# A change to a kernel

A Trainium2 kernel in Tile for eight cores. Each change is traced through the code before it is run; then its result is given, and at the end why.

## The inputs

From the reference program:

~~~python
kernel_name = 'mk_rec_standalone_d1_rec_r8_cb001e'
_drawn_inputs = setup_float32
def setup_float32(seed: int=0):
    np.random.seed(seed)
    _w = jnp.asarray
    def _rec_inputs():
        import jax
        import jax.numpy as jnp
        _rk = jax.random.key(0)
        r_inputs = -0.000849101 + 1.0004 * jax.random.normal(jax.random.fold_in(_rk, 1), (512, 39, 16), jnp.float32)
        return r_inputs
    r_inputs = _rec_inputs()
    def _L0_rec_setup():
        import jax, jax.numpy as jnp
        import numpy as np
        B, F0, D = (256, 39, 16)
        LAYER_SIZES = [128, 128, 128]
        key = jax.random.key(0)
        ks = jax.random.split(key, 1 + 2 * len(LAYER_SIZES))
        inputs = jax.random.normal(ks[0], (B, F0, D), dtype=jnp.float32)
        out = {'inputs': inputs}
        field_nums = [F0]
        for i, size in enumerate(LAYER_SIZES):
            fk = field_nums[-1]
            fan_in = F0 * fk
            scale = np.sqrt(2.0 / (fan_in + size)).astype(np.float32)
            out[f'w{i}'] = jax.random.normal(ks[1 + 2 * i], (F0, fk, size), dtype=jnp.float32) * scale
            out[f'b{i}'] = jnp.zeros((size,), dtype=jnp.float32)
            field_nums.append(size // 2)
        return out
    _L0_rec_all = _L0_rec_setup()
    _L0_rec_in = {k: v for k, v in _L0_rec_all.items() if k in ('w0', 'w1', 'w2', 'b0', 'b1', 'b2')}
    del _L0_rec_all
    return {'r_inputs': r_inputs, 'L0_rec_w0': _L0_rec_in['w0'], 'L0_rec_w1': _L0_rec_in['w1'], 'L0_rec_w2': _L0_rec_in['w2'], 'L0_rec_b0': _L0_rec_in['b0'], 'L0_rec_b1': _L0_rec_in['b1'], 'L0_rec_b2': _L0_rec_in['b2']}
def setup_float32(seed=0):
    import zlib
    import numpy as np
    out = dict(_drawn_inputs(seed))
    spreads = {'L0_rec_b0': (0.0, 0.1), 'L0_rec_b1': (0.0, 0.1), 'L0_rec_b2': (0.0, 0.1)}
    factors = {}
    for name, (base, spread) in spreads.items():
        noise = np.random.default_rng([zlib.crc32(name.encode()), seed]).standard_normal(out[name].shape)
        drawn = base * np.exp(spread * noise) if base else spread * noise
        out[name] = jnp.asarray(drawn.astype(out[name].dtype))
    for name, factor in factors.items():
        out[name] = (out[name] * factor).astype(out[name].dtype)
    return out
def setup_inputs():
    return {k: jnp.asarray(v).astype(jnp.bfloat16) for k, v in setup_float32(0).items()}
~~~

## The kernel

This version passes the check below.

~~~python
import concourse.bass as bass
import ml_dtypes
import numpy as np
from concourse import mybir
BF = mybir.dt.bfloat16
F32 = mybir.dt.float32
ALU = mybir.AluOpType
ACTF = mybir.ActivationFunctionType
AX = mybir.AxisListType
EQ = ALU.is_equal
BLOC = 64
NC = 4
NB = BLOC // NC
N = NB * 16
H = BLOC // 2
FIELDS = [list(range(a, a + 15, 2)) for a in (0, 1, 16, 17)] + [list(range(31, 39))]
XA, XB, XP, GG = 0, 2, 7, 9
def input_shard_spec():
    return {"r_inputs": (("core_a", "core_b", "hbm"), None, None)}
def tables():
    tab = np.zeros((49, 11, 128), np.float32)
    spare = [(i, list(range(i, 7))[a:a + 2]) for i in range(7) for a in range(0, 7 - i, 2)]
    for kl in range(16):
        i, js = spare[kl]
        for h8 in range(8):
            p = 8 * kl + h8
            for g in range(2):
                tab[2 * kl + g, XA + g, p] = 1
                if h8:
                    tab[2 * kl + g, XP + g, p] = 1
                elif g < len(js):
                    j = js[g]
                    tab[32 + j, XP + g, p] = 1
                    tab[7 * i + j, GG + g, p] = 1
                    tab[7 * j + i, GG + g, p] = 1
            for t in range(5):
                tab[FIELDS[t][h8] if t < 4 or h8 else 32 + i, XB + t, p] = 1
    return tab.astype(ml_dtypes.bfloat16)
def kernel(tc, ins, outs):
    nc = tc.nc
    x, out = ins["r_inputs"], outs[0]
    w0, w1, w2 = ins["L0_rec_w0"], ins["L0_rec_w1"], ins["L0_rec_w2"]
    bs = [ins["L0_rec_b0"], ins["L0_rec_b1"], ins["L0_rec_b2"]]
    tab_d = nc.inline_tensor(tables())
    with tc.sbuf_pool(name="c", bufs=1) as cp, tc.sbuf_pool(name="zp", bufs=12) as zp, \
            tc.tile_pool(name="dr", bufs=1, space=bass.MemoryType.DRAM) as dr, \
            tc.tile_pool(name="pz", bufs=2, space=bass.MemoryType.PSUM) as pz, \
            tc.tile_pool(name="pb", bufs=4, space=bass.MemoryType.PSUM) as pb, \
            tc.tile_pool(name="ps", bufs=1, space=bass.MemoryType.PSUM) as ps, \
            tc.manual_schedule():
        x0 = cp.tile([39, BLOC, 16], BF, name="x0")
        tab = cp.tile([49, 11, 128], BF, name="tab")
        xs = dr.tile([39, H * 16], BF, name="xs")
        w0s = cp.tile([128, 5, 2, 128], BF, name="w0s")
        wT = cp.tile([128, 4, 128], BF, name="wT")
        w0c = cp.tile([49, 128], BF, name="w0c")
        w4 = cp.tile([128, 2, 128], BF, name="w4")
        bb = cp.tile([128, 3], BF, name="bb")
        bias = cp.tile([128, 3], F32, name="bias")
        wl = [cp.tile([128, 5, 4, 128], BF, name=f"wl{i}") for i in range(2)]
        xb = cp.tile([128, 2, 5, 2 * N], BF, name="xb")
        xa = cp.tile([128, 2, 2, 2 * N], BF, name="xa")
        xp = cp.tile([128, 2, 2, 2 * N], BF, name="xp")
        r = [cp.tile([128, BLOC, 16], BF, name=f"r{i}") for i in range(3)]
        xk = [cp.tile([128, 4, BLOC * 16], BF, name=f"xk{i}") for i in range(2)]
        S = [cp.tile([128, BLOC], BF, name=f"S{i}") for i in range(3)]
        one = cp.tile([128, 1], BF, name="one")
        warm = cp.tile([128, 512], BF, name="warm")
        ident = cp.tile([128, 128], BF, name="ident")
        idm = cp.tile([128, 16, 8], BF, name="idm")
        mask = cp.tile([128, 1], F32, name="mask")
        pre = cp.tile([1, 1], BF, name="pre")
        x0f = x0[:].rearrange("p b d -> p (b d)")
        idmf = idm[:].rearrange("p k h -> p (k h)")
        def cols(c):
            return slice(c * N, (c + 1) * N)
        def at(tile, s, c):
            return tile[:, c // 2, s, (c % 2) * N:(c % 2 + 1) * N]
        def fields(w, t):
            f = FIELDS[t]
            return w[f[0]:f[-1] + 1:f[1] - f[0]]
        def ldx(eng, lo, hi):
            eng.dma_start(out=x0[:, lo:hi], in_=x[lo:hi].rearrange("b h d -> h b d"))
        def ldw0(eng, t):
            if t in (1, 3):
                eng.dma_start(out=w0s[:, t, 1], in_=fields(w0, t)[:, 1:32:2, :].rearrange("h k s -> k h s"))
            else:
                eng.dma_start(out=w0s[:, t].rearrange("p g s -> p (g s)"),
                              in_=fields(w0, t)[:, 0:32, :].rearrange("h (k g) s -> k h (g s)", g=2))
        def ldwT(eng, i):
            if i < 2:
                eng.dma_start(out=wT[:, i], in_=w0[1:32:2, 16 * i:16 * i + 15:2, :])
            else:
                eng.dma_start(out=wT[:, i], in_=w0[i - 2:32:2, 31:39, :])
        def ldw(eng, i, t):
            eng.dma_start(out=wl[i][:, t].rearrange("p g s -> p (g s)"),
                          in_=fields((w1, w2)[i], t).rearrange("h (k g) s -> k h (g s)", g=4))
        nc.vector.memset(one[:], 1.0)
        nc.vector.memset(warm[:], 0.0)
        ldx(nc.sync, 0, NB)
        nc.sync.dma_start(out=tab[:], in_=tab_d[:])
        nc.sync.dma_start(out=xs[:].rearrange("h (b d) -> h b d", d=16), in_=x[H:].rearrange("b h d -> h b d"))
        ldx(nc.sync, NB, H)
        for t in range(4):
            ldw0(nc.sync, t)
        nc.gpsimd.affine_select(out=ident[:], in_=one[:].to_broadcast([128, 128]), pattern=[[-1, 128]], base=0,
                                channel_multiplier=1, compare_op=EQ, fill=0.0)
        ldwT(nc.gpsimd, 0)
        ldwT(nc.gpsimd, 1)
        nc.gpsimd.tensor_copy(idm[:], ident[:].rearrange("p (k h) -> p k h", h=8))
        nc.gpsimd.memset(idm[:, :, 0], 0.0)
        ldw0(nc.gpsimd, 4)
        ldwT(nc.gpsimd, 2)
        ldwT(nc.gpsimd, 3)
        nc.gpsimd.dma_start(out=w0c[:], in_=w0[32:39, 32:39, :])
        for i in range(3):
            nc.gpsimd.dma_start(out=bb[:, i:i + 1], in_=bs[i][:].rearrange("(s o) -> s o", o=1))
        nc.vector.memset(S[0][0:64], 0.0)
        nc.vector.memset(S[1][0:64], 0.0)
        nc.scalar.activation(pre[:], one[0:1, :], ACTF.Relu)
        pw = ps.tile([128, 512], F32, name="s")
        for _ in range(4):
            nc.tensor.matmul(pw[:], warm[:, 0:128], warm[:], start=True, stop=True)
        def rep(us, q, dst, copy):
            w = q.stop - q.start
            p = pb.tile([128, 512], F32, name="pb")
            for i, u in enumerate(us):
                nc.tensor.matmul(p[:, i * w:(i + 1) * w], tab[0:39, u], x0f[:, q], start=True, stop=True)
            copy(dst, p[:, 0:len(us) * w] if len(us) == 1 else p[:].rearrange("p (u n) -> p u n", u=len(us)))
        act, dve = nc.scalar.copy, nc.vector.tensor_copy
        def rep_xa(c, copy):
            rep((XA, XA + 1), cols(c), at(xa, slice(0, 2), c), copy)
        def rep_xb(c, t, copy):
            rep((XB + t, XB + t + 2), cols(c), at(xb, slice(t, t + 3, 2), c), copy)
        def rep_xp(c, copy):
            rep((XP, XP + 1), cols(c), at(xp, slice(0, 2), c), copy)
        def rep_x4(c, copy):
            rep((XB + 4,), cols(c), at(xb, 4, c), copy)
        def mult(eng, dst, a, b):
            eng.tensor_tensor(dst, a, b, op=ALU.mult)
        def prod0(c, part, eng):
            if part == 0:
                zt = zp.tile([128, 2, 2, N], BF, name="zt")
                mult(eng, zt[:], at(xb, slice(0, 3, 2), c).unsqueeze(2).to_broadcast([128, 2, 2, N]),
                     at(xa, slice(0, 2), c).unsqueeze(1).to_broadcast([128, 2, 2, N]))
                return [(w0s[:, 2 * i, g], zt[:, i, g]) for i in range(2) for g in range(2)]
            zt = zp.tile([128, 2, N], BF, name="zs")
            if part == 1:
                mult(eng, zt[:], at(xb, slice(1, 4, 2), c), at(xa, slice(1, 2), c).to_broadcast([128, 2, N]))
                return [(w0s[:, 2 * i + 1, 1], zt[:, i]) for i in range(2)]
            mult(eng, zt[:], at(xb, slice(4, 5), c).to_broadcast([128, 2, N]), at(xp, slice(0, 2), c))
            return [(w4[:, g], zt[:, g]) for g in range(2)]
        def prod(li, c, t, eng):
            q = cols(c)
            zt = zp.tile([128, 4, N], BF, name="zt")
            mult(eng, zt[:], at(xb, slice(t, t + 1), c).to_broadcast([128, 4, N]), xk[li - 1][:, :, q])
            return [(wl[li - 1][:, t, g], zt[:, g]) for g in range(4)]
        def mm(z, pairs, first=False, last=False):
            for i, (w, m) in enumerate(pairs):
                nc.tensor.matmul(z[:], w, m, start=first and i == 0, stop=last and i == len(pairs) - 1)
        def relu(z, li, c):
            nc.scalar.activation(r[li][:, c * NB:(c + 1) * NB].rearrange("p b d -> p (b d)"), z[:], ACTF.Relu, bias=bias[:, li:li + 1])
        def spread(li, c, engs):
            rf = r[li][:].rearrange("p b d -> p (b d)")
            for g in range(4):
                engs[g].dma_start(out=xk[li][:, g, cols(c)], in_=rf[g:64:4, cols(c)].unsqueeze(1).to_broadcast([16, 8, N]))
        def zero():
            return pz.tile([128, N], F32, name="z")
        def dsum(li, c):
            lo = 64 if li < 2 else 0
            with nc.allow_low_precision("f32 sum of 16, rounded once to the output type"):
                nc.vector.tensor_reduce(S[li][lo:128, c * NB:(c + 1) * NB], r[li][lo:128, c * NB:(c + 1) * NB], AX.X, ALU.add)
        def asum(li, b):
            nc.scalar.activation(r[li][64:128, b], r[li][64:128, b], ACTF.Relu, accum_out=S[li][64:128, b:b + 1])
        SP4 = [nc.sync] * 4
        rep_xa(0, dve)
        rep_xb(0, 0, act)
        rep_xb(0, 1, act)
        rep_xp(0, act)
        rep_x4(0, act)
        a0 = prod0(0, 0, nc.vector)
        nc.vector.tensor_tensor(w0s[:, 0:3:2, 1], w0s[:, 0:3:2, 1], wT[:, 0:2], op=ALU.add)
        a1 = prod0(0, 1, nc.vector)
        a2 = prod0(0, 2, nc.vector)
        rep_xa(1, dve)
        z0 = zero()
        mm(z0, a0, first=True)
        rep_xb(1, 0, act)
        mm(z0, a1)
        rep_xb(1, 1, act)
        p4 = ps.tile([128, 512], F32, name="s")
        nc.tensor.matmul(p4[:, 0:256], idmf, w0s[:, 4].rearrange("p g s -> p (g s)"), start=True, stop=False)
        nc.tensor.matmul(p4[:, 0:256], idmf, wT[:, 2:4].rearrange("p g s -> p (g s)"), start=False, stop=False)
        for g in range(2):
            nc.tensor.matmul(p4[:, 128 * g:128 * g + 128], tab[0:49, GG + g], w0c[:], start=False, stop=g == 1)
        act(w4[:].rearrange("p g s -> p (g s)"), p4[:, 0:256])
        nc.gpsimd.tensor_copy(bias[:], bb[:])
        mm(z0, a2, last=True)
        rep_xp(1, act)
        relu(z0, 0, 0)
        rep_x4(1, act)
        nc.sync.dma_start(out=xa[:, 1].rearrange("p g n -> p (g n)"), in_=xs[0:32].rearrange("(k g) n -> k (g n)", g=2).unsqueeze(1).to_broadcast([16, 8, 4 * N]))
        nc.sync.dma_start(out=x0f[:, 2 * N:], in_=xs[:])
        for a in range(2):
            nc.sync.dma_start(out=xb[:, 1, 2 * a:2 * a + 2].rearrange("p g n -> p (g n)"), in_=xs[16 * a:16 * a + 16].rearrange("(h q) n -> h (q n)", q=2).unsqueeze(0).to_broadcast([16, 8, 4 * N]))
        spread(0, 0, [nc.sync, nc.sync, nc.gpsimd, nc.gpsimd])
        for t in range(5):
            ldw((nc.sync, nc.gpsimd)[t % 2], 0, t)
        b0 = prod0(1, 0, nc.vector)
        b1 = prod0(1, 1, nc.vector)
        b2 = prod0(1, 2, nc.vector)
        z1 = zero()
        mm(z1, b0, first=True)
        mm(z1, b1)
        mm(z1, b2, last=True)
        relu(z1, 0, 1)
        spread(0, 1, SP4)
        h = slice(2 * N, 4 * N)
        for u, dst in ((XP, xp[:, 1, 0]), (XP + 1, xp[:, 1, 1]), (XB + 4, xb[:, 1, 4])):
            rep((u,), h, dst, act)
        with nc.allow_low_precision("0/1"):
            nc.vector.tensor_reduce(mask[:], idmf, AX.X, ALU.max)
        dsum(0, 0)
        for c in (2, 3):
            z = zero()
            a = prod0(c, 0, nc.vector)
            b = prod0(c, 1, nc.vector)
            d = prod0(c, 2, nc.gpsimd)
            mm(z, a, first=True)
            mm(z, b)
            mm(z, d, last=True)
            relu(z, 0, c)
            spread(0, c, SP4)
        for i in range(2):
            if i:
                for t in range(5):
                    ldw(nc.sync, 1, t)
        sums = [(0, b) for b in range(16, 64)] + [(1, b) for b in range(0, 64)]
        done = 0
        mine = [cp.tile([BLOC, 128], BF, name=f"mine{i}") for i in range(3)]
        every = [cp.tile([BLOC, 8, 128], BF, name=f"every{i}") for i in range(3)]
        orow = out[:, :].rearrange("(r b) s -> b r s", r=8)
        def send(i, n, rows, c0):
            act(mine[i][0:n], tp[0:n, 0:128])
            with tc.collective(replica_groups=[list(range(8))], shared_outs=[every[i][0:n]], sems=1) as cc:
                (recv,) = cc.sems
                inc = cc.remote_dma_broadcast_einops(every[i][0:n], mine[i][0:n], remote_sem=recv, repeat="R p f -> S p R f")
                cc.wait_inc(recv, inc, acquire=[every[i][0:n]])
            nc.sync.dma_start(out=orow[rows, :, c0:c0 + 128], in_=every[i][0:n])
        for li in (1, 2):
            for c in range(NC):
                z = zero()
                ts = [0, 1, 2, 3, 4]
                ps_ = {}
                for t in ts:
                    if c == 0 and t == 4:
                        nc.vector.tensor_scalar(wl[li - 1][:, 4], wl[li - 1][:, 4], mask[:], None, op0=ALU.mult)
                    ps_[t] = prod(li, c, t, nc.gpsimd if t == 3 else nc.vector)
                order = [0, 1, 2, 4, 3]
                for n, t in enumerate(order):
                    mm(z, ps_[t], first=n == 0, last=n == 4)
                relu(z, li, c)
                if li == 1:
                    spread(1, c, SP4)
                    if c == 3:
                        dsum(0, 1)
                else:
                    dsum(2, c)
                if li == 1 and c < 3:
                    dsum(0, c + 1)
                if li == 2:
                    dsum(1, c)
                    if c == 3:
                        pass
        tp = ps.tile([128, 512], F32, name="s")
        for i in range(2):
            nc.tensor.matmul(tp[0:64, 64 * i:64 * i + 64], S[i][:], ident[:, 64:128], start=True, stop=True)
        send(0, 64, slice(0, 64), 0)
        tp = ps.tile([128, 512], F32, name="s")
        nc.tensor.matmul(tp[0:64, 0:128], S[2][:], ident[:], start=True, stop=True)
        send(2, 64, slice(0, 64), 128)
~~~

## The check

Each version is built for the chip and then run in the instruction-level simulator with its race detector on. The run must end, and the outputs must be finite and agree with the reference within bounds. A version can fail by a data race, a semaphore race, a deadlock, NaN or inf, wrong values, a read of memory that it has not written, or a refusal by the build. The simulator fills memory that was never written with NaN and refuses most reads of bytes that still belong to an earlier tile. Tile gives a tile its slot at its first write; tiles of one tag take their slots in the order in which the code first writes them, while other ready work may be reordered; a deadlock over slots is found when the kernel is built. The race detector takes semaphore waits and drains, with what follows from them, as order. Queue order serves between TensorE's matmuls and transposes, except in the row-tile case below; on another engine it does not order a compute instruction's write after an earlier compute instruction's read, whatever the distance. It also counts as data races, when nothing orders them, two engines on one PSUM bank and 32-partition quadrant, reads included; two matmuls from different row tiles of one tiling mode into one bank and quadrant; and two Pool instructions in which different Q7 cores both read or both write the same 16 partitions, the cores being counted from each operand's start partition. A wait on an engine's compute instruction covers its earlier compute instructions. Most reads of SBUF or PSUM bytes last written under another tensor's name are refused, padding included.

## Change 1, to the kernel above

~~~diff
--- before.py
+++ after.py
@@ -45,7 +45,7 @@
     with tc.sbuf_pool(name="c", bufs=1) as cp, tc.sbuf_pool(name="zp", bufs=12) as zp, \
             tc.tile_pool(name="dr", bufs=1, space=bass.MemoryType.DRAM) as dr, \
             tc.tile_pool(name="pz", bufs=2, space=bass.MemoryType.PSUM) as pz, \
-            tc.tile_pool(name="pb", bufs=4, space=bass.MemoryType.PSUM) as pb, \
+            tc.tile_pool(name="pb", bufs=5, space=bass.MemoryType.PSUM) as pb, \
             tc.tile_pool(name="ps", bufs=1, space=bass.MemoryType.PSUM) as ps, \
             tc.manual_schedule():
         x0 = cp.tile([39, BLOC, 16], BF, name="x0")
@@ -62,10 +62,9 @@
         xa = cp.tile([128, 2, 2, 2 * N], BF, name="xa")
         xp = cp.tile([128, 2, 2, 2 * N], BF, name="xp")
         r = [cp.tile([128, BLOC, 16], BF, name=f"r{i}") for i in range(3)]
-        xk = [cp.tile([128, 4, BLOC * 16], BF, name=f"xk{i}") for i in range(2)]
+        xk = [cp.tile([128, NC, 4, N], BF, name=f"xk{i}") for i in range(2)]
         S = [cp.tile([128, BLOC], BF, name=f"S{i}") for i in range(3)]
         one = cp.tile([128, 1], BF, name="one")
-        warm = cp.tile([128, 512], BF, name="warm")
         ident = cp.tile([128, 128], BF, name="ident")
         idm = cp.tile([128, 16, 8], BF, name="idm")
         mask = cp.tile([128, 1], F32, name="mask")
@@ -96,31 +95,33 @@
             eng.dma_start(out=wl[i][:, t].rearrange("p g s -> p (g s)"),
                           in_=fields((w1, w2)[i], t).rearrange("h (k g) s -> k h (g s)", g=4))
         nc.vector.memset(one[:], 1.0)
-        nc.vector.memset(warm[:], 0.0)
         ldx(nc.sync, 0, NB)
         nc.sync.dma_start(out=tab[:], in_=tab_d[:])
         nc.sync.dma_start(out=xs[:].rearrange("h (b d) -> h b d", d=16), in_=x[H:].rearrange("b h d -> h b d"))
         ldx(nc.sync, NB, H)
-        for t in range(4):
+        for t in (0, 2, 1, 3):
             ldw0(nc.sync, t)
-        nc.gpsimd.affine_select(out=ident[:], in_=one[:].to_broadcast([128, 128]), pattern=[[-1, 128]], base=0,
-                                channel_multiplier=1, compare_op=EQ, fill=0.0)
         ldwT(nc.gpsimd, 0)
         ldwT(nc.gpsimd, 1)
-        nc.gpsimd.tensor_copy(idm[:], ident[:].rearrange("p (k h) -> p k h", h=8))
-        nc.gpsimd.memset(idm[:, :, 0], 0.0)
         ldw0(nc.gpsimd, 4)
         ldwT(nc.gpsimd, 2)
         ldwT(nc.gpsimd, 3)
+        def ldbias(i):
+            nc.gpsimd.dma_start(out=bb[:, i:i + 1], in_=bs[i][:].rearrange("(s o) -> s o", o=1))
         nc.gpsimd.dma_start(out=w0c[:], in_=w0[32:39, 32:39, :])
-        for i in range(3):
-            nc.gpsimd.dma_start(out=bb[:, i:i + 1], in_=bs[i][:].rearrange("(s o) -> s o", o=1))
+        ldbias(0)
+        nc.gpsimd.affine_select(out=ident[:], in_=one[:].to_broadcast([128, 128]), pattern=[[-1, 128]], base=0,
+                                channel_multiplier=1, compare_op=EQ, fill=0.0)
+        nc.gpsimd.tensor_copy(idm[:], ident[:].rearrange("p (k h) -> p k h", h=8))
+        nc.gpsimd.memset(idm[:, :, 0], 0.0)
         nc.vector.memset(S[0][0:64], 0.0)
         nc.vector.memset(S[1][0:64], 0.0)
         nc.scalar.activation(pre[:], one[0:1, :], ACTF.Relu)
-        pw = ps.tile([128, 512], F32, name="s")
-        for _ in range(4):
-            nc.tensor.matmul(pw[:], warm[:, 0:128], warm[:], start=True, stop=True)
+        def busy(n):
+            pw = ps.tile([128, 512], F32, name="s")
+            for _ in range(n):
+                nc.tensor.matmul(pw[:], one[:].to_broadcast([128, 128]), one[:].to_broadcast([128, 512]), start=True, stop=True)
+        busy(6)
         def rep(us, q, dst, copy):
             w = q.stop - q.start
             p = pb.tile([128, 512], F32, name="pb")
@@ -153,7 +154,7 @@
         def prod(li, c, t, eng):
             q = cols(c)
             zt = zp.tile([128, 4, N], BF, name="zt")
-            mult(eng, zt[:], at(xb, slice(t, t + 1), c).to_broadcast([128, 4, N]), xk[li - 1][:, :, q])
+            mult(eng, zt[:], at(xb, slice(t, t + 1), c).to_broadcast([128, 4, N]), xk[li - 1][:, c])
             return [(wl[li - 1][:, t, g], zt[:, g]) for g in range(4)]
         def mm(z, pairs, first=False, last=False):
             for i, (w, m) in enumerate(pairs):
@@ -163,7 +164,14 @@
         def spread(li, c, engs):
             rf = r[li][:].rearrange("p b d -> p (b d)")
             for g in range(4):
-                engs[g].dma_start(out=xk[li][:, g, cols(c)], in_=rf[g:64:4, cols(c)].unsqueeze(1).to_broadcast([16, 8, N]))
+                engs[g].dma_start(out=xk[li][:, c, g], in_=rf[g:64:4, cols(c)].unsqueeze(1).to_broadcast([16, 8, N]))
+        def spread_out(li, c):
+            scr = dr.tile([64, N], BF, name=f"scr{li}{c}")
+            nc.scalar.dma_start(out=scr[:], in_=r[li][0:64, c * NB:(c + 1) * NB].rearrange("p b d -> p (b d)"))
+            return scr
+        def spread_in(li, c, scr):
+            nc.sync.dma_start(out=xk[li][:, c].rearrange("p g n -> p (g n)"),
+                              in_=scr[:].rearrange("(k g) n -> k (g n)", g=4).unsqueeze(1).to_broadcast([16, 8, 4 * N]))
         def zero():
             return pz.tile([128, N], F32, name="z")
         def dsum(li, c):
@@ -171,8 +179,8 @@
             with nc.allow_low_precision("f32 sum of 16, rounded once to the output type"):
                 nc.vector.tensor_reduce(S[li][lo:128, c * NB:(c + 1) * NB], r[li][lo:128, c * NB:(c + 1) * NB], AX.X, ALU.add)
         def asum(li, b):
-            nc.scalar.activation(r[li][64:128, b], r[li][64:128, b], ACTF.Relu, accum_out=S[li][64:128, b:b + 1])
-        SP4 = [nc.sync] * 4
+            with nc.allow_low_precision("f32 sum of 16, rounded once to the output type"):
+                nc.scalar.activation(r[li][64:128, b], r[li][64:128, b], ACTF.Relu, accum_out=S[li][64:128, b:b + 1])
         rep_xa(0, dve)
         rep_xb(0, 0, act)
         rep_xb(0, 1, act)
@@ -183,9 +191,9 @@
         a1 = prod0(0, 1, nc.vector)
         a2 = prod0(0, 2, nc.vector)
         rep_xa(1, dve)
+        rep_xb(1, 0, act)
         z0 = zero()
         mm(z0, a0, first=True)
-        rep_xb(1, 0, act)
         mm(z0, a1)
         rep_xb(1, 1, act)
         p4 = ps.tile([128, 512], F32, name="s")
@@ -194,30 +202,33 @@
         for g in range(2):
             nc.tensor.matmul(p4[:, 128 * g:128 * g + 128], tab[0:49, GG + g], w0c[:], start=False, stop=g == 1)
         act(w4[:].rearrange("p g s -> p (g s)"), p4[:, 0:256])
-        nc.gpsimd.tensor_copy(bias[:], bb[:])
+        nc.gpsimd.tensor_copy(bias[:, 0:1], bb[:, 0:1])
         mm(z0, a2, last=True)
+        relu(z0, 0, 0)
         rep_xp(1, act)
-        relu(z0, 0, 0)
         rep_x4(1, act)
         nc.sync.dma_start(out=xa[:, 1].rearrange("p g n -> p (g n)"), in_=xs[0:32].rearrange("(k g) n -> k (g n)", g=2).unsqueeze(1).to_broadcast([16, 8, 4 * N]))
         nc.sync.dma_start(out=x0f[:, 2 * N:], in_=xs[:])
         for a in range(2):
             nc.sync.dma_start(out=xb[:, 1, 2 * a:2 * a + 2].rearrange("p g n -> p (g n)"), in_=xs[16 * a:16 * a + 16].rearrange("(h q) n -> h (q n)", q=2).unsqueeze(0).to_broadcast([16, 8, 4 * N]))
         spread(0, 0, [nc.sync, nc.sync, nc.gpsimd, nc.gpsimd])
+        ldbias(1)
+        ldbias(2)
         for t in range(5):
-            ldw((nc.sync, nc.gpsimd)[t % 2], 0, t)
+            ldw((nc.sync, nc.gpsimd)[t > 2], 0, t)
         b0 = prod0(1, 0, nc.vector)
         b1 = prod0(1, 1, nc.vector)
         b2 = prod0(1, 2, nc.vector)
         z1 = zero()
         mm(z1, b0, first=True)
         mm(z1, b1)
-        mm(z1, b2, last=True)
-        relu(z1, 0, 1)
-        spread(0, 1, SP4)
         h = slice(2 * N, 4 * N)
         for u, dst in ((XP, xp[:, 1, 0]), (XP + 1, xp[:, 1, 1]), (XB + 4, xb[:, 1, 4])):
             rep((u,), h, dst, act)
+        mm(z1, b2, last=True)
+        relu(z1, 0, 1)
+        scr = spread_out(0, 1)
+        spread_in(0, 1, scr)
         with nc.allow_low_precision("0/1"):
             nc.vector.tensor_reduce(mask[:], idmf, AX.X, ALU.max)
         dsum(0, 0)
@@ -230,52 +241,56 @@
             mm(z, b)
             mm(z, d, last=True)
             relu(z, 0, c)
-            spread(0, c, SP4)
-        for i in range(2):
-            if i:
-                for t in range(5):
-                    ldw(nc.sync, 1, t)
-        sums = [(0, b) for b in range(16, 64)] + [(1, b) for b in range(0, 64)]
-        done = 0
+            scr = spread_out(0, c)
+            spread_in(0, c, scr)
+        nc.gpsimd.tensor_copy(bias[:, 1:3], bb[:, 1:3])
+        for t in range(5):
+            ldw(nc.sync, 1, t)
+        sums = [(0, b) for b in range(16, 64)] + [(1, b) for b in range(16)]
         mine = [cp.tile([BLOC, 128], BF, name=f"mine{i}") for i in range(3)]
         every = [cp.tile([BLOC, 8, 128], BF, name=f"every{i}") for i in range(3)]
         orow = out[:, :].rearrange("(r b) s -> b r s", r=8)
-        def send(i, n, rows, c0):
+        def send(i, tp, b0, n, c0):
             act(mine[i][0:n], tp[0:n, 0:128])
             with tc.collective(replica_groups=[list(range(8))], shared_outs=[every[i][0:n]], sems=1) as cc:
                 (recv,) = cc.sems
                 inc = cc.remote_dma_broadcast_einops(every[i][0:n], mine[i][0:n], remote_sem=recv, repeat="R p f -> S p R f")
                 cc.wait_inc(recv, inc, acquire=[every[i][0:n]])
-            nc.sync.dma_start(out=orow[rows, :, c0:c0 + 128], in_=every[i][0:n])
-        for li in (1, 2):
-            for c in range(NC):
-                z = zero()
-                ts = [0, 1, 2, 3, 4]
-                ps_ = {}
-                for t in ts:
-                    if c == 0 and t == 4:
-                        nc.vector.tensor_scalar(wl[li - 1][:, 4], wl[li - 1][:, 4], mask[:], None, op0=ALU.mult)
-                    ps_[t] = prod(li, c, t, nc.gpsimd if t == 3 else nc.vector)
-                order = [0, 1, 2, 4, 3]
-                for n, t in enumerate(order):
-                    mm(z, ps_[t], first=n == 0, last=n == 4)
-                relu(z, li, c)
-                if li == 1:
-                    spread(1, c, SP4)
-                    if c == 3:
-                        dsum(0, 1)
-                else:
-                    dsum(2, c)
-                if li == 1 and c < 3:
-                    dsum(0, c + 1)
-                if li == 2:
-                    dsum(1, c)
-                    if c == 3:
-                        pass
+            nc.sync.dma_start(out=orow[b0:b0 + n, :, c0:c0 + 128], in_=every[i][0:n])
+        def flip(li, b0, n, tp, c0):
+            lo = 64 if li < 2 else 0
+            nc.tensor.matmul(tp[0:n, c0:c0 + 128 - lo], S[li][:, b0:b0 + n], ident[:, lo:128], start=True, stop=True)
+        seq = [(li, c) for li in (1, 2) for c in range(NC)]
+        for n, (li, c) in enumerate(seq):
+            z = zero()
+            pr = {}
+            for t in range(5):
+                if c == 0 and t == 4:
+                    nc.vector.tensor_scalar(wl[li - 1][:, 4], wl[li - 1][:, 4], mask[:], None, op0=ALU.mult)
+                pr[t] = prod(li, c, t, nc.gpsimd if t == 3 else nc.vector)
+            if n:
+                pl, pc = seq[n - 1]
+                if (pl, pc) != (1, 0):
+                    dsum(pl, pc)
+            for i, t in enumerate((0, 1, 2, 4, 3)):
+                mm(z, pr[t], first=i == 0, last=i == 4)
+                if n == 7 and i == 1:
+                    tp = ps.tile([128, 512], F32, name="s")
+                    flip(0, 0, 64, tp, 0)
+                    flip(1, 0, 64, tp, 64)
+                    send(0, tp, 0, 64, 0)
+                if n == 7 and i == 3:
+                    tp = ps.tile([128, 512], F32, name="s")
+                    flip(2, 0, 48, tp, 0)
+                    send(1, tp, 0, 48, 128)
+            relu(z, li, c)
+            if li == 1:
+                scr = spread_out(1, c)
+                spread_in(1, c, scr)
+            for _ in range(10):
+                if sums:
+                    asum(*sums.pop(0))
+        dsum(2, 3)
         tp = ps.tile([128, 512], F32, name="s")
-        for i in range(2):
-            nc.tensor.matmul(tp[0:64, 64 * i:64 * i + 64], S[i][:], ident[:, 64:128], start=True, stop=True)
-        send(0, 64, slice(0, 64), 0)
-        tp = ps.tile([128, 512], F32, name="s")
-        nc.tensor.matmul(tp[0:64, 0:128], S[2][:], ident[:], start=True, stop=True)
-        send(2, 64, slice(0, 64), 128)
+        flip(2, 48, 16, tp, 0)
+        send(2, tp, 48, 16, 128)
~~~

### Trace

1. The hunks in order.
 - Pool `pb` goes from 4 to 5 buffers. `xk` is reshaped to `[128, NC, 4, N]`. `warm` is removed.
 - Prologue: the `ldw0` order changes, `ident`/`idm` are built after the Pool DMAs, `ldbias` splits the bias loads, and `busy(6)` multiplies broadcasts of `one`.
 - `prod` and `spread` index `xk[..][:, c]`. `spread_out`/`spread_in` are new and go through DRAM tiles `scr{li}{c}`.
 - `asum` gains `allow_low_precision`, and `SP4` goes.
 - `rep_xb(1, 0)` and `relu(z0, 0, 0)` move up. `bias` is filled in two parts, and the `ldw` queues change.
 - `mm(z1, b2)` moves after the three `rep` calls over `h`.
 - Tail: `sums` is now used, `send` takes `tp, b0, n`, `flip` is new, layers 1 and 2 run over `seq`, and there are three sends instead of two.

2. PSUM space. `pz` has one tag with 2 buffers, `pb` has 5, and `ps` has tag "s" with 1. Each tile pads to one bank, so the total is 2 + 5 + 1 = 8 banks, exactly what PSUM has. In SBUF, `xk` keeps 4·1024 elements per partition and `warm` frees 1 KiB. Space closes.

3. `busy(6)`. Is the operand legal and written? `one[:].to_broadcast([128, 512])` is a step-0 free pattern over a `[128, 1]` bf16 tile in SBUF, with 512 columns into one bank. The Trainium skill's page on TensorE gives a column-step range for fast weight load that contains 0. `nc.vector.memset(one[:], 1.0)` writes it first. `pw` is never read, and `p4` takes the slot after PE-only accesses. Closed.

4. `ident` and `idm` on Pool. `affine_select`, `tensor_copy` and `memset(idm[:, :, 0])` keep their relative order, and every operand starts at partition 0, so each Q7 core meets only its own partitions. The consumers are the `p4` matmuls and the `mask` reduce, both later. Does Pool block on anything that needs `idm`? The DMAs ahead of it load inputs only. Closed.

5. Bias. `bias[:, 0:1]` comes from `bb[:, 0:1]` after `ldbias(0)`, and layer 0's relus read only column 0. `ldbias(1)` and `ldbias(2)` write the other columns of `bb`, and `tensor_copy(bias[:, 1:3], bb[:, 1:3])` precedes the `seq` loop, whose relus read `bias[:, 1:2]` and `bias[:, 2:3]`. No column is read before it is written. The Pool spreads of `spread(0, 0, ...)` wait on `relu(z0)`, whose bias copy is earlier on Pool: no cycle.

6. `pb` rotation and the moved lines. Tiles 1 to 5 are xa0, xb00, xb01, xp0 and x40. Tile 6 (xa1) reuses slot 1 after the DVE copy of xa0, and tile 7 (xb10) waits for an ACT copy. `a0` needs only earlier copies. `mm(z1, b2)` now follows three `rep` calls that need `x0f[:, 2N:]` from `xs`. Those DMAs stand on SP before `spread(0, 0)`, and `relu(z0)` stands earlier on ACT. Nothing there waits on `z1`. The z1 group stays open in its own bank while the `rep` matmuls set `start` in other banks, so no bits of z1 are cleared.

7. The spread through DRAM. `spread_out` writes `scr` as `[64, 256]` from `r[li][0:64, c*16:(c+1)*16]`. `spread_in` views it as `[16, 1024]`: row k holds fields 4k to 4k+3. It repeats each row 8 times into `xk[li][:, c]`, viewed as `[128, 1024]`. Partition 8k+h, group g therefore holds field 4k+g. The direct `spread` gives `rf[g:64:4]`, whose k-th row is also 4k+g, and `ldw` uses `(k g)` with g=4. The layouts match. Is DRAM ordering at risk between the ACT and SP queues? `scr` is a Tile tile, so its read after write gets a completion wait. Each `scr` has its own name.

8. `xk` coverage. Layer 0 fills c = 0 by `spread`, 1 by `spread_out(0, 1)`, and 2 and 3 in the loop. Layer 1 fills `xk[1]` at n = 0 to 3. At n = 4 `prod(2, 0, ...)` reads `xk[1][:, 0]`, filled at n = 0; n = 7 reads chunk 3, filled at n = 3. Closed.

9. Sums. `sums` has 48 + 16 = 64 entries, ten per trip. n = 0 takes (0, 16) to (0, 25), n = 4 finishes (0, 63) and starts layer 1, and n = 6 takes the last four. Entries (1, b) for b < 16 read chunk 0 of `r[1]`, written by `relu` at n = 0. `dsum(0, 0)` covers b 0 to 15 of layer 0. `dsum(pl, pc)` skips (1, 0), gives (1, 1) to (1, 3) at n = 2 to 4, (2, 0) to (2, 2) at n = 5 to 7, and (2, 3) after the loop. Every column of `S` has exactly one producer, and rows 0:64 of `S[0]` and `S[1]` are memset.

10. `asum` itself. Values are already nonnegative, so Relu repeats them in place. Output and input are the same bytes of one instruction, and later readers of `r` take rows 0:64 only. The accumulator adds fp32 results along the free dimension per the Trainium skill's ScalarE tables page, here 16 elements, and lands in bf16 under `allow_low_precision`. Could it add to an unwritten `S` cell? The ScalarE accumulator belongs to the engine, and `accum_out` names where it goes; nothing printed shows a read of `S`. The handling of a bf16 `accum_out` is unprinted and stays a small risk.

11. Trip n = 7. After `mm` with i = 1, `flip(0)` writes `tp[0:64, 0:64]` and `flip(1)` `tp[0:64, 64:128]`. The second `start` clears bits, not data. `S[0]` and `S[1]` are complete by n = 6. After i = 3, `flip(2, 0, 48)` needs columns 0:48 of `S[2]`: `dsum(2, 2)` is issued on DVE after this trip's products and before the matmuls. The second `tp` waits for `act(mine[0])`, which waits on flips already issued. `relu(z, 2, 3)` follows both ACT copies, and neither waits on it. No cycle.

12. Zt slots. At most 5 tiles per trip go into 12 slots. The releases come from the previous trips' matmuls, which need only earlier products. `dsum` after the products waits on the previous `relu`, which waits on earlier matmuls. Closed.

13. Sends. Rows 0:64 go to columns 0:128; rows 0:48 and 48:64 go to columns 128:256. Together they tile the output. `mine` and `every` have three distinct tiles. `flip(2, 48, 16)` reads columns 48:64 after `dsum(2, 3)`. All eight cores run the three collectives in the same order, and Pool's product for t = 3 is issued before the first one. The internals of `tc.collective` with 48 or 16 partitions, and its semaphore allocation, are not printed.

14. Weighing. No fault is met. The riskiest new access is the accumulated write `accum_out=S[li][64:128, b:b + 1]`, closed by its `allow_low_precision` wrapper and the one-producer count of step 9. Next come the collectives inside trip 7, closed by the queue order of step 11. The forecast is that the version passes.

Verdict before the run: it passes the check (chance of passing: 83 in 100).

### Result

The version passed the check.

## Why change 1 passed

A near version read memory that it had not written, or went out of bounds:

~~~text
concourse.bass_interp.WorkerFailure: Worker process crashed during simulation: 1 (exit code 1), 2 (exit code 1), 3 (exit code 1), 4 (exit code 1), 5 (exit code 1), 6 (exit code 1), 7 (exit code 1), 8 (exit code 1)
Worker 1 raised RuntimeError: Attempt to read data for sbuf tensor S2_135 (id: 26) accessed memory that's partially uninitialized
(The other workers' errors are in this exception's `raised`, and on stderr.)
~~~

From that version to this one:

~~~diff
--- before.py
+++ after.py
@@ -269,4 +269,8 @@
                     nc.vector.tensor_scalar(wl[li - 1][:, 4], wl[li - 1][:, 4], mask[:], None, op0=ALU.mult)
                 pr[t] = prod(li, c, t, nc.gpsimd if t == 3 else nc.vector)
+            if n:
+                pl, pc = seq[n - 1]
+                if (pl, pc) != (1, 0):
+                    dsum(pl, pc)
             for i, t in enumerate((0, 1, 2, 4, 3)):
                 mm(z, pr[t], first=i == 0, last=i == 4)
@@ -280,8 +284,4 @@
                     flip(2, 0, 48, tp, 0)
                     send(1, tp, 0, 48, 128)
-            if n:
-                pl, pc = seq[n - 1]
-                if (pl, pc) != (1, 0):
-                    dsum(pl, pc)
             relu(z, li, c)
             if li == 1:
~~~

The easiest break is the early read in trip n = 7, `flip(2, 0, 48, tp, 0)`. It reads `S[2][:, 0:48]`, while `S[2]` has no memset and is filled only by `dsum(2, c)`, 16 columns at a time.

Trips n = 5 and n = 6 run `dsum(2, 0)` and `dsum(2, 1)`, giving columns 0 to 31. Columns 32 to 47 come from `dsum(2, 2)`, called in trip 7 itself. In the passing version `if n:` and `dsum(pl, pc)` stand before the `mm` loop, so that write precedes the flip in the code and Tile's dependency makes the matmul wait for it.

The near version calls the same `dsum` after the loop. There the flip has no earlier writer for 16 of its 48 columns, and Tile tracks dependencies from the order in which the instructions are traced. The message fits: `sbuf tensor S2_135` is "partially uninitialized", and moving those four lines is the whole difference. The message names the tensor but not the instruction; only the two flips over `S[2]` read it, and the last one reads columns that `dsum(2, 3)` has written, so the reader is `flip(2, 0, 48, tp, 0)`.

The first flips are safe in both versions: `S[0]` is complete after n = 4, and `S[1]` after n = 6, when `sums` empties. The last flip takes columns 48 to 63 after `dsum(2, 3)`.

On a chip. No chip run of this version is shown, and a pass in the simulator leaves that open.

The trace in hindsight. The forecast was right. Step 11 decided it: it needs columns 0:48 of `S[2]` and places `dsum(2, 2)` "before the matmuls", which is exactly the line that the near version moved. Step 9's count holds: 64 `asum` entries, the last four at n = 6.

Step 4 is false in "The consumers are the `p4` matmuls and the `mask` reduce": `flip` also reads `ident[:, lo:128]`, as does the copy into `idm`. Both come later, so its finding stands. Step 10 is false in "later readers of `r` take rows 0:64 only": `dsum` reads rows 64:128 of `r[1]` and all rows of `r[2]`. It never reads a chunk that `asum` rewrites, so that finding stands too.

Step 14 ranked `accum_out` as riskiest, although step 11's read was the one that had failed. The pass settles, for build and simulator, the doubts left open in steps 10 and 13: the bf16 `accum_out` and the collectives over 48 and 16 partitions.

To carry over. When a read of part of a result is moved into the loop that still produces it, list which trip writes each column and check that the last of those writes stands before the read in the code.
